# A change to a kernel

A Trainium2 kernel in raw Bass. Each change is traced through the code before it is run; then its result is given, and at the end why.

## The kernel

This version passes the check below. Parts that the changes do not touch are left out, as marked.

~~~python
import concourse.bass as bass
from concourse import mybir
from contextlib import ExitStack
class Steps:
    def __init__(self, eng, sem, i, per, first=0):
        self.eng, self.sem, self.start, self.per, self.n = eng, sem, i * per + first, per, 0
    def did(self, ins):
        self.n += 1
        ins.then_inc(self.sem, 1)
    def link(self, ins):
        self.did(ins)
        self.eng.wait_ge(self.sem, self.start + self.n)
    def end(self):
        assert self.n == self.per, (self.n, self.per)
def gnn_stack(nc, a, out):
    f32, bf16, i32 = mybir.dt.float32, mybir.dt.bfloat16, mybir.dt.int32
    ALU, ACT, AX = mybir.AluOpType, mybir.ActivationFunctionType, mybir.AxisListType.X
    ds = bass.ds
    x_in, src_in, dst_in, w_in = a["x"], a["src"], a["dst"], a["edge_weight"]
    P, F = 128, 128
    N, E = x_in.shape[0], src_in.shape[0]
    NB = -(-N // P)
    NFULL = N // P
    NREST = N - NFULL * P
    NP = NB * P
# ... lines 26 to 29 left out
    S4 = 4
    U = S4 * HU
    G = -(-(E // P + NB) // U)
    T = G * U
    TQ = T // 4
    TP = T + 1 + (P * J - E) // P
    CB = 5
    CH = NB // CB
    CN = CB * P
    BIG = float(2.0 ** 120)
    NG = J // HU
# ... lines 41 to 44 left out
    with ctx:
# ... lines 46 to 54 left out
        relT_dram = [dram("relT_by_src", [T, P], bf16), dram("relT_by_dst", [T, P], bf16)]
# ... lines 56 to 61 left out
        t_k2 = dram("t_k2", [NP, 256])
        t_v2 = dram("t_v2", [NP, 256])
        t_h3 = dram("t_h3", [NP, F])
        x = sb("x_nodes", [P, NB, F])
        acc = sb("acc", [P, NB, 512])
        big = sb("big", [P, NB, 512])
        h2T = sb("h2T", [P, NP])
# ... lines 69 to 77 left out
        def view(base, at, shape, dt=f32):
            n = 1
            for s in shape:
                n *= s
            words = n if dt in (f32, i32) else n // 2
            v = base[:, at:at + words]
            if dt != f32:
                v = v.bitcast(dt)
            if len(shape) == 2:
                v = v.rearrange("p (a b) -> p a b", a=shape[0])
            if len(shape) == 3:
                v = v.rearrange("p (a b c) -> p a b c", a=shape[0], b=shape[1])
            return v
        def carve(at, shape, dt=f32):
            return view(work, at, shape, dt)
        accf = acc[:, :, :].rearrange("p a b -> p (a b)")
        bigf = big[:, :, :].rearrange("p a b -> p (a b)")
# ... lines 95 to 104 left out
        relB = carve(10240, [2, HU * P], bf16)
# ... lines 106 to 188 left out
        hT = carve(1920, [CN])
# ... lines 190 to 192 left out
        ps = ctx.enter_context(nc.psum_tensor("ps", [P, 8, 512], f32))
        psf = ps[:, :, :].rearrange("p a b -> p (a b)")
        psum_blocks = psf[:, 0:NP].rearrange("p (b f) -> p b f", f=P)
# ... lines 196 to 200 left out
        rest = view(accf, 12000, [NB, 4])
        pE = sb("pE", [P, 2, HU, 4])
        zE = sb("zE", [P, 2, HU, 4])
        aS = sb("aS", [P, 2 * HU, 4])
        xl = bigf[:, 0:NP].rearrange("p (b f) -> p b f", f=F)
        q2 = bigf[:, 0:2 * NP].rearrange("p (b f) -> p b f", f=256)
        s2 = bigf[:, 2 * NP:3 * NP].rearrange("p (b f) -> p b f", f=F)
# ... lines 208 to 216 stand in the diff
        bv_part = carve(6528, [512], bf16)
        wlin = h2T[:, 384:512]
        watt = sb("watt", [P, 8])
        blinT = sb("blinT", [P, 1])
        battb = sb("battb", [P, 4])
        wq1 = sb("wq1", [P, 512])
        wk1 = h2T[:, 928:1440]
# ... lines 224 to 227 left out
        bs1T = sb("bs1T", [P, 4])
        bv4 = view(h2T, 2688, [4, 128])[0:12]
        bv12 = sb("bv12", [12, 4, 128], bf16)
        third = sb("third", [12, 4])
        w3 = h2T[:, 1440:1696]
# ... lines 233 to 238 stand in the diff
        w01 = h2T[:, 0:128]
        brow = h2T[:, 128:384].rearrange("p (a b) -> p a b", a=2)
        bf_b = sb("bf_b", [P, 2])
        s_cst = sem("constants_ready")
        s_x = sem("x_loaded")
# ... lines 244 to 251 left out
        s_gate = sem("pool_gate")
# ... lines 253 to 258 left out
        s_relB = [sem("rel_rows0"), sem("rel_rows1")]
        s_dloB = [sem("dlo_rows0"), sem("dlo_rows1")]
        s_gath = [sem(f"gathered{k}") for k in range(S4)]
        s_out = sem("out_written")
        s_wt = sem("weights_loaded")
        s_wT = sem("weights_transposed")
        s_wTe = sem("weights_transposed_copied")
        NWT = 38
        block = ctx.enter_context(nc.Block())
        NLN = 9
# ... lines 269 to 278 stand in the diff
            return t[ds(i * CN, CN), :].rearrange("(b p) f -> p b f", p=P)
        made = {}
        def ph(name):
            if name not in made:
                made[name] = sem(name)
            return made[name]
        rounds = {n: r for r, n in enumerate(("L0h1", "L0h2", "L1C", "L2A", "L2C", "L2D", "L2F", "L3"))}
        rel_rounds = {n: r for r, n in enumerate(("L1", "L1C", "L2A", "L2D"))}
        EARLIER = {"L0h2": 1, "L3": 2, "L2D": 1}
        SHARED = {"L0h1": "sum", "L0h2": "sum", "L3": "sum", "L2A": "dot", "L2D": "dot"}
        RING = {"L0h2": 0, "L1C": 1, "L2A": 2, "L2C": 3, "L2D": 4, "L2F": 5}
        CLOSED = {"L0h1": 1, "L0h2": 2, "L1C": 3, "L2F": 4, "L3": 5}
        KEPT = {"L0h1": 1, "L1C": 2, "L2C": 3}
        SCORED = {"L1": 1, "L2A": 2, "L2D": 3}
        TURNED = {"n0": 0, "n1": CH + 1, "n2": 2 * (CH + 1), "n3": 3 * (CH + 1), "n4": 4 * (CH + 1)}
# ... lines 294 to 301 stand in the diff
            return i * S4 + h
        def nth(name, i, h):
            return EARLIER.get(name, 0) * G * S4 + half_no(i, h)
        def sig(name, what):
            return ph(SHARED.get(name, name) + what)
# ... lines 307 to 309 left out
        def gathered(name, i):
            return (rounds[name] * G + i + 1) * HU * 16
        def rel_count(name, i, h):
            return (rel_rounds[name] * G * 2 + i * 2 + h // 2 + 1) * 16
        def loaded_blocks(engine, o, i, h):
            return [b for c in (0, QU) for b in nc.values_load_multi_w_load_instructions(
                blk[o][0:1, ds(i * U + h * HU + c, QU)], engines=[engine], min_val=0, max_val=NB - 1,
                skip_runtime_bounds_check_because="the sort counts block ends and takes the minimum with NB - 1")[1]]
        def tiles_of(i, h):
            return ds(i * U + h * HU, HU)
        def each_half(eng, half):
            with eng.Fori(0, G) as i:
                for h in range(S4):
                    half(i, h)
# ... lines 324 to 336 left out
        def _(sp):
# ... lines 338 to 346 left out
            def key_rows(o):
                sp.wait_ge(ph("keyT_written"), 16 * o + 16)
                with sp.Fori(0, NG // 2) as i:
                    for s in (0, 1):
                        sp.wait_ge(ph("key_rows_used"), o * NG + i * 2 + s + 1)
                        at = ds(i * 2 * HU + s * HU, HU)
                        sp.dma_start(loB[:, s, :], loT_dram[o][at, :].rearrange("t e -> (t e)").partition_broadcast(P)).then_inc(s_rowsB[s], 16)
# ... lines 354 to 359 left out
            for n, nm in enumerate(("b0", "b1", "fc0", "fc1")):
                v = a["L0_gnn_" + nm]
                v = v if n < 2 else v.rearrange("a b -> (a b)")
                sp.dma_start(brow[:, n // 2, (n % 2) * 64:(n % 2) * 64 + 64], v.partition_broadcast(P)).then_inc(s_w0, 16)
            for n in (0, 1):
                sp.dma_start(bf_b[:, n:n + 1], a[f"L0_gnn_bf{n}"].partition_broadcast(P)).then_inc(s_w0, 16)
# ... lines 366 to 384 left out
            with sp.Fori(0, CH) as i:
                sp.wait_ge(ph("n0_evac"), i + 2)
                sp.dma_start(table_rows(t_v0, i), vs).then_inc(ph("n0_table"), 16)
                sp.wait_ge(ph("n0_table"), i * 16 + 16)
                sp.sem_inc(ph("node_stored"), 1)
# ... lines 390 to 395 left out
            def rel_rows_out(o):
                sp.wait_ge(s_rele, 2 if o == 0 else 3)
                sp.dma_start(relT_dram[o].rearrange("(q r) e -> r q e", q=4), relTs[0:TQ, :, :]).then_inc(s_relw, 16)
                if o == 0:
                    sp.dma_start(dloT_dram.rearrange("(q r) e -> r q e", q=4), dloTs[0:TQ, :, :]).then_inc(s_relw, 16)
            def rel_rows(name, o):
                used = ph("rel_used")
                if name == "L1":
                    sp.sem_inc(used, 2)
                with sp.Fori(0, G) as i:
                    for h in range(S4):
                        sp.wait_ge(used, rel_rounds[name] * G * S4 + half_no(i, h) + 1)
                        rows_h = relT_dram[o][tiles_of(i, h), :].rearrange("t e -> (t e)")
                        sp.dma_start(relB[:, h % 2, :], rows_h.partition_broadcast(P)).then_inc(s_relB[h % 2], 16)
                        if name == "L1":
                            dlo_h = dloT_dram[tiles_of(i, h), :].rearrange("t e -> (t e)")
                            sp.dma_start(dloB[:, h % 2, :], dlo_h.partition_broadcast(P)).then_inc(s_dloB[h % 2], 16)
            def node_table(name, table, tile):
                with sp.Fori(0, CH) as i:
                    sp.wait_ge(ph("node_filled"), FILLED[name] + i + 1)
                    sp.dma_start(table_rows(table, i), tile).then_inc(ph(name + "_table"), 16)
                    sp.wait_ge(ph(name + "_table"), i * 16 + 16)
                    sp.sem_inc(ph("node_stored"), 1)
# ... lines 419 to 421 left out
            sp.dma_start(t_v1.rearrange("(b p) f -> p b f", p=P), acc[:, :, 64:129]).then_inc(ph("v1_table"), 16)
# ... lines 423 to 425 left out
            rel_rows("L1", 0)
# ... lines 427 to 433 left out
            rel_rows("L1C", 1)
            sp.wait_ge(ph("kept"), KEPT["L1C"])
            for i in range(CH):
                sp.wait_ge(ph("node_filled"), FILLED["n2"] + i + 1)
                sp.dma_start(table_rows(t_h2, i), hs2[i % 2]).then_inc(ph("n2_table"), 16)
                sp.wait_ge(ph("n2_table"), i * 16 + 16)
                sp.sem_inc(ph("node_stored"), 1)
# ... lines 441 to 458 stand in the diff
            sp.dma_start(out[NFULL * P:N, :], x[0:NREST, NFULL, :]).then_inc(s_out, 16)
            sp.wait_ge(s_out, 32)
        @block.gpsimd
        def _(pool):
# ... lines 463 to 475 left out
            def gate(s, n):
                pool.wait_ge(s, n)
                pool.sem_inc(s_gate, 1)
            def scatter(o):
                def slots(i, h, free):
                    if free:
                        pool.wait_ge(s_sc[h], (o * (NG // NS) + i) * HU * 16)
                        pool.sem_inc(s_gate, 1)
                    pool.wait_ge(ph("rows_ready"), o * NG + i * NS + h + 1)
                    pool.sem_inc(s_gate, 1)
                    j = i * NS * HU + h * HU
                    at = slice(h * HU, (h + 1) * HU)
                    nc.gpsimd.tensor_copy(sc_idx[:, at], rowI[o][:, ds(j, HU)]).then_inc(s_cp, 1)
                    nc.gpsimd.tensor_copy(sc_rec[o][:, at, :], recE[o][:, ds(j, HU), :]).then_inc(s_cp, 1)
# ... lines 490 to 512 left out
            def gathers(name, o, table, width, landing):
                r = rounds[name]
                if name in RING and RING[name] == 0:
                    pool.sem_inc(ph("ring_free"), S4)
                def slots(i, h, again):
                    if again:
                        pool.wait_ge(s_gath[h], (r * G + i) * HU * 16)
                        pool.sem_inc(s_gate, 1)
                    nc.gpsimd.tensor_copy(idx_slot[:, h * HU:(h + 1) * HU],
                                          rec[o][:, tiles_of(i, h), 0].bitcast(i32)).then_inc(ph("indices"), 1)
# ... lines 523 to 540 left out
                with pool.Fori(1, G - 1) as i:
                    for h in range(S4):
                        half(i, h, (i, h + 1) if h < S4 - 1 else (i + 1, 0), True)
                for h in range(S4):
                    half(G - 1, h, (G - 1, h + 1) if h < S4 - 1 else None, True)
            gate(s_filled, 32)
            scatter(0)
            gate(s_rec, 16)
            gate(ph("n0_table"), CH * 16)
            gate(ph("rows_ready"), 2 * NG)
            gathers("L0h1", 0, t_v0, 128, ring)
            gate(ph("v1_table"), 16)
            gathers("L0h2", 0, t_v1, 65, ring)
            scatter(1)
            gate(ph("pos_written"), 16)
# ... lines 556 to 558 left out
                    bass.IndirectOffsetOnAxis(ap=node_pos[:, b:b + 1], axis=0)).then_inc(ph("node_values"), 16)
            gate(ph("xl_table"), 32)
            gathers("L1C", 1, t_xl, 140, ring140)
            gate(ph("n2_table"), 16 * CH)
            gate(ph("stage_free"), FREE["n2"])
# ... lines 564 to 573 stand in the diff
            gathers("L3", 1, t_h3, F, ring)
        @block.vector
        def _(dve):
            V = nc.vector
            flow = Steps(dve, ph("flow"), 0, 0)
            link = flow.link
            def bc(v, n):
                return v.unsqueeze(len(v.shape)).to_broadcast(list(v.shape) + [n])
            link(V.memset(kI, NP))
            link(V.memset(oI, NP))
# ... lines 584 to 641 left out
            def rows_of_edges(o):
# ... lines 643 to 653 left out
                def mask(i, s):
                    g = o * NG + i * 2 + s
                    dve.wait_ge(ph("compared"), g + 1)
                    V.tensor_tensor(earlier[:, s, :].rearrange("p (k e) -> p k e", e=P), psf[:, s * 1024:s * 1024 + HU * P].rearrange("p (k e) -> p k e", e=P),
                                    lower.unsqueeze(1).to_broadcast([P, HU, P]), ALU.mult).then_inc(ph("masked"), 1)
                def then(i, s):
# ... lines 660 to 674 left out
                    V.scalar_tensor_tensor(rowI[o][:, ds(i * 2 * HU + s * HU, HU)], low_, float(TP), high_, ALU.mult, ALU.add).then_inc(ph("rows_ready"), 1)
# ... lines 676 to 708 left out
            def sweep_one_hots(name, o, weighted):
                def half(i, h):
                    dve.wait_ge(sig(name, "_product"), nth(name, i, h) + 1)
                    s = h % 2
                    at = slice(s * HU, (s + 1) * HU)
                    if weighted:
                        one_hots(ohm[:, at, :], o, i, h).then_inc(sig(name, "_plain"), 1)
                        dve.wait_ge(sig(name, "_plain"), nth(name, i, h) + 1)
                        w = rec[o][:, tiles_of(i, h), 2:3].to_broadcast([P, HU, P])
                        V.tensor_tensor(oh[:, at, :], ohm[:, at, :], w, ALU.mult).then_inc(sig(name, "_onehot"), 1)
                    else:
                        one_hots(oh[:, at, :], o, i, h).then_inc(sig(name, "_onehot"), 1)
# ... lines 721 to 733 left out
            with dve.Fori(0, CH) as i:
                s = Steps(dve, ph("node_dve"), i, NLN, DONE["n0"])
                dve.wait_ge(ph("node_turned"), TURNED["n0"] + i + 1)
                layer_norm(s, x[:, ds(i * CB, CB), :], lambda: dve.wait_ge(ph("node_root"), ROOTS["n0"] + i + 1))
# ... lines 738 to 748 left out
            dve.wait_ge(ph("n0_table"), 16 * CH)
# ... lines 750 to 797 left out
            with dve.Fori(0, CH) as i:
                s = Steps(dve, ph("node_dve"), i, N1, DONE["n1"])
                dve.wait_ge(ph("node_turned"), TURNED["n1"] + i + 1)
                layer_norm(s, x[:, ds(i * CB, CB), :], lambda: dve.wait_ge(ph("node_root"), ROOTS["n1"] + i + 1))
                s.link(V.tensor_scalar(hs, hs, 0.0, None, ALU.max))
                dve.wait_ge(ph("node_mm"), MM["n1"] + i + 1)
# ... lines 804 to 806 left out
                pa = psf[:, 3072:3072 + CB * 8].rearrange("p (b f) -> p b f", f=8)
# ... lines 808 to 824 left out
            def scores_first(i, h):
# ... lines 826 to 830 left out
                dve.wait_ge(ph("L1_onehot"), half_no(i, h) + 1)
                dve.sem_inc(ph("rel_used"), 1)
                hi = ohhi1[:, s, :].rearrange("p (k b) -> p k b", b=26)[:, :, 0:NB]
                V.tensor_tensor(hi, bc(dhiF[:, tiles_of(i, h)], NB),
                                bval[:, 0:NB].unsqueeze(1).to_broadcast([P, HU, NB]), ALU.is_equal).then_inc(ph("L1_high"), 1)
# ... lines 836 to 927 left out
            def looked_up(name, i, h):
                v = looked[:, h % 2, :].rearrange("p (k f) -> p k f", f=4)
                dve.wait_ge(sig(name, "_looked"), half_no(i, h) + 3)
                V.tensor_reduce(v, ps[:, 7, 0:HU * 12].rearrange("p (k c f) -> p k f c", c=3, f=4), AX,
                                ALU.add).then_inc(ph(name + "_read"), 1)
                dve.wait_ge(ph(name + "_read"), half_no(i, h) + 2)
                return v
            def messages_first(i, h):
                s = h % 2
                dve.wait_ge(ph("L1C_looked"), half_no(i, h) + 1)
                rel_one_hots("L1C", i, h, ohTb[:, s, :]).then_inc(ph("rel_used"), 1)
                dve.wait_ge(ph("L1C_product"), half_no(i, h) + 1)
                one_hots(oh[:, s * HU:(s + 1) * HU, :], 1, i, h).then_inc(ph("L1C_onehot"), 1)
            def messages(i, h):
# ... lines 942 to 950 left out
                dve.wait_ge(ph("L1C_exp"), half_no(i, h) + 1)
# ... lines 952 to 965 left out
            dve.sem_inc(ph("node_stored"), 1)
            def norm_n2(i):
                s = Steps(dve, ph("node_dve"), i, N2, DONE["n2"])
                if i >= 2:
                    dve.wait_ge(ph("node_turned"), TURNED["n2"] + i)
                    dve.wait_ge(ph("node_stored"), STORED["n2"] + i)
                layer_norm(s, x[:, i * CB:(i + 1) * CB, :], lambda: dve.wait_ge(ph("node_root"), ROOTS["n2"] + i + 1), hs2[i % 2])
                s.link(V.tensor_scalar(hs2[i % 2], hs2[i % 2], 0.0, None, ALU.max))
                dve.sem_inc(ph("node_filled"), 1)
                s.end()
            def keep_n2(i):
# ... lines 977 to 980 left out
                V.tensor_tensor(node1[:, i * CB:(i + 1) * CB, 0:4], ps[:, 7, 0:CB * 4].rearrange("p (b f) -> p b f", f=4),
                                qk_rows[:, :, F].unsqueeze(1).to_broadcast([P, CB, 4]), ALU.add).then_inc(ph("n2_evac"), 1)
# ... lines 983 to 987 left out
            dve.wait_ge(ph("n2_evac"), CH * (CB + 1))
            link(V.tensor_copy(rest, node1[:, :, 0:4]))
            split(link, [node12[:, :, c, :] for c in range(3)], rest)
            dve.sem_inc(ph("stage_free"), 1)
            def scores_l2a(i, h, nxt):
# ... lines 993 to 1016 left out
                V.tensor_tensor(alpha[:, tiles_of(i, h), :], aS[:, sl, :], pl, ALU.add).then_inc(sig("L2A", "_scored"), 1)
            def one_hots_l2a(i, h):
                s = h % 2
                dve.wait_ge(sig("L2A", "_looked"), half_no(i, h) + 1)
                rel_one_hots("L2A", i, h, ohTq[:, s, :])
                rel_one_hots("L2A", i, h, ohT[:, s, :]).then_inc(ph("rel_used"), 1)
            def with_next(eng, half):
                with eng.Fori(0, G - 1) as i:
                    for h in range(S4):
                        half(i, h, (i, h + 1) if h < S4 - 1 else (i + 1, 0))
                for h in range(S4):
                    half(G - 1, h, (G - 1, h + 1) if h < S4 - 1 else None)
            one_hots_l2a(0, 0)
            with_next(dve, scores_l2a)
            dve.wait_ge(sig("L2A", "_scored"), G * S4 + 2)
# ... lines 1032 to 1043 left out
            def values_l2c(i, h, nxt):
                s = h % 2
                m = half_no(i, h)
                blocks = loaded_blocks(mybir.EngineType.DVE, 1, i, h)
                def add(k):
                    dve.wait_ge(ph("L2C_product"), m * HU + k + 1 + 4)
                    part = acc[:, ds(blocks[k], 1), :]
                    V.tensor_tensor(part, part, ps[:, k % 4, :].unsqueeze(1), ALU.add).then_inc(ph("L2C_added"), 1)
# ... lines 1052 to 1061 left out
                    dve.wait_ge(ph("L2C_added"), m * HU + k + 4)
                    add(k)
            link(V.tensor_scalar(flags, bc(deg[1][:, :], 12), 0.0, None, ALU.is_gt))
            dve.sem_inc(ph("flags_ready"), 1)
            weighted_one_hots(0, 0)
# ... lines 1067 to 1092 stand in the diff
            def scores_l2d(i, h, nxt):
                s = h % 2
                m = nth("L2D", i, h)
                sl = slice(s * HU, (s + 1) * HU)
                def total(k):
                    dve.wait_ge(sig("L2D", "_multiplied"), m * HU + k + 5)
                    V.tensor_reduce(aS[:, s * HU + k, 0:2], ps[:, k % 4, 0:2 * P].rearrange("p (h c) -> p h c", h=2), AX,
                                    ALU.add).then_inc(sig("L2D", "_reduced"), 1)
                dve.wait_ge(s_gath[h], gathered("L2D", i))
                for k in range(HU):
                    dve.wait_ge(sig("L2D", "_q"), m * HU + k + 1)
                    q = ps[:, k % 4, 0:2 * P]
                    V.tensor_tensor(q, q, ring256[:, h * HU + k, :], ALU.mult).then_inc(sig("L2D", "_multiplied"), 1)
                    if k > 0:
                        total(k - 1)
                    if k == 3 and nxt:
                        one_hots_l2d(*nxt)
                total(HU - 1)
                dve.sem_inc(ph("ring_free"), 1)
# ... lines 1112 to 1118 stand in the diff
            dve.wait_ge(ph("sm_back"), 6)
            link(V.memset(zero_b, 0.0))
            dve.sem_inc(ph("sums_zero"), 1)
            def mix(i, h):
                s = h % 2
                m = half_no(i, h)
                dve.wait_ge(ph("L2F_product"), m + 1)
                one_hots(ohv[:, s * HU:(s + 1) * HU, :], 1, i, h).then_inc(ph("L2F_onehot"), 1)
                V.tensor_copy(relw[:, s, :, 1:3], alpha[:, tiles_of(i, h), 0:2]).then_inc(ph("L2F_weights"), 1)
# ... lines 1128 to 1135 left out
            each_half(dve, mix)
            dve.wait_ge(ph("closed"), CLOSED["L2F"])
            link(V.tensor_tensor(x[:, :, :], x[:, :, :], psum_blocks, ALU.add))
            link(V.tensor_tensor(x[:, :, :], x[:, :, :], s2, ALU.add))
# ... lines 1140 to 1145 left out
            dve.sem_inc(ph("node_stored"), 1)
            with dve.Fori(0, CH) as i:
                s = Steps(dve, ph("node_dve"), i, N3, DONE["n3"])
                part = ds(i * CB, CB)
                dve.wait_ge(ph("node_turned"), TURNED["n3"] + i + 1)
                dve.wait_ge(ph("node_stored"), STORED["n3"] + i + 1)
                layer_norm(s, x[:, part, :], lambda: dve.wait_ge(ph("node_root"), ROOTS["n3"] + i * 2 + 1))
                s.link(V.tensor_scalar(hs, hs, 0.0, None, ALU.max))
                layer_norm(s, hs, lambda: dve.wait_ge(ph("node_root"), ROOTS["n3"] + i * 2 + 2))
# ... lines 1155 to 1157 left out
                dve.sem_inc(ph("node_filled"), 1)
                s.link(V.tensor_tensor(x[:, part, :], x[:, part, :], rows3[:, 2:3, :].to_broadcast([P, CB, F]), ALU.add))
                dve.wait_ge(ph("node_mm"), MM["n3"] + i + 1)
# ... lines 1161 to 1164 left out
            dve.sem_inc(ph("stage_free"), 1)
# ... lines 1166 to 1170 left out
            with dve.Fori(0, CH) as i:
                s = Steps(dve, ph("node_dve"), i, 2, DONE["n4"])
                part = ds(i * CB, CB)
                dve.wait_ge(ph("node_turned"), TURNED["n4"] + i + 1)
                s.link(V.tensor_tensor(hs, acc[:, part, 0:F], bc(sums[:, part, 3], F), ALU.mult))
                dve.wait_ge(ph("node_mm"), MM["n4"] + i + 1)
# ... lines 1177 to 1181 left out
        def _(act):
            A = nc.scalar
            act.sem_inc(ph("counts_kept"), 2)
            def keep_counts(o):
                act.wait_ge(ph("keyT_turned"), o + 1)
                A.activation(loTs[0:JQ, :, :].rearrange("p q e -> p (q e)"), ps[0:JQ, 7, :], ACT.Copy).then_inc(ph("keyT_copied"), 1)
                with act.Fori(0, NG // 2) as i:
                    for s in (0, 1):
                        act.wait_ge(ph("counted"), o * NG + i * 2 + s + 3)
                        A.activation(counts[:, :, ds(i * 2 * HU + s * HU, HU)],
                                     ps[:, 4 + s, 0:HU * NB].rearrange("p (k b) -> p b k", b=NB), ACT.Copy).then_inc(ph("counts_kept"), 1)
            def high_bases(o):
                act.wait_ge(ph("bases"), o + 1)
                with act.Fori(0, NG // 2) as i:
                    for s in (0, 1):
                        act.wait_ge(ph("found"), o * NG + i * 2 + s + 1)
                        A.activation(base_hi[:, s, :].rearrange("p (k b) -> p k b", b=NB), bases_of(i, s),
                                     ACT.Copy).then_inc(ph("base_high"), 1)
# ... lines 1200 to 1202 left out
            act.sem_inc(ph("node_stored"), 1)
            with act.Fori(0, CH) as i:
                act.wait_ge(ph("node_dve"), DONE["n0"] + i * NLN + VAR)
                A.activation(st[:, 32:32 + CB], st[:, 24:24 + CB], ACT.Sqrt).then_inc(ph("node_root"), 1)
                act.wait_ge(ph("node_turned"), TURNED["n0"] + i + 2)
                act.wait_ge(ph("node_mm"), MM["n0"] + i + 1)
                A.activation(hT, psf[:, 0:CN], ACT.Copy).then_inc(ph("node_hT"), 1)
                act.wait_ge(ph("node_mm"), MM["n0"] + i + 2)
                act.wait_ge(ph("node_stored"), STORED["n0"] + i + 1)
                A.activation(vs.rearrange("p b f -> p (b f)"), psf[:, 1024:1024 + CN], ACT.Copy).then_inc(ph("n0_evac"), 1)
# ... lines 1213 to 1216 left out
            A.activation(relTs[0:TQ, :, :].rearrange("p q e -> p (q e)"), ps[0:TQ, 7, :], ACT.Copy).then_inc(s_rele, 1)
            act.wait_ge(s_relp, 2)
            A.activation(dloTs[0:TQ, :, :].rearrange("p q e -> p (q e)"), ps[0:TQ, 6, :], ACT.Copy).then_inc(s_rele, 1)
            act.wait_ge(s_w0, 128)
            for hop in (0, 1):
                act.wait_ge(ph("l0e_sum"), hop + 1)
                A.activation(l0_small[:, 4, 0:NB], l0_small[:, 3, 0:NB], ACT.Sigmoid,
                             bias=bf_b[:, hop:hop + 1]).then_inc(ph("l0e_gate"), 1)
# ... lines 1225 to 1229 left out
            A.activation(w3T[:, :, :].rearrange("p a b -> p (a b)"), ps[:, 5, 0:256], ACT.Copy).then_inc(s_wTe, 1)
# ... lines 1231 to 1237 left out
            A.activation(qk_rows[:, 3, :], ps[:, 6, 129:258], ACT.Copy).then_inc(s_wTe, 1)
            act.sem_inc(ph("n1_xlT"), 1)
            with act.Fori(0, CH) as i:
                act.wait_ge(ph("node_dve"), DONE["n1"] + i * (NLN + 3) + VAR)
                A.activation(st[:, 32:32 + CB], st[:, 24:24 + CB], ACT.Sqrt).then_inc(ph("node_root"), 1)
                act.wait_ge(ph("node_turned"), TURNED["n1"] + i + 2)
                act.wait_ge(ph("n1_xlT"), i + 1)
                A.activation(hT, psf[:, 0:CN], ACT.Copy).then_inc(ph("node_hT"), 1)
                act.wait_ge(ph("n1_xlT"), i + 2)
                A.activation(xlT, psf[:, 2048:2048 + CN], ACT.Identity, bias=blinT[:, 0:1]).then_inc(ph("n1_xlTe"), 1)
            def softmax(n, H, show, factor=1.0):
                act.wait_ge(ph("sm_keys_turned"), n + 1)
                A.activation(keyR[0:TQ, :], ps[0:TQ, 4, :], ACT.Copy).then_inc(ph("sm_keys_copied"), 1)
                act.wait_ge(ph("sm_ends_turned"), n + 1)
                A.activation(rows[0:H, 0, 0:TQ], ps[0:H, 5, 0:TQ], ACT.Copy)
                A.activation(rows[0:H, 1, 0:TQ], ps[0:H, 5, P:P + TQ], ACT.Copy).then_inc(ph("sm_ends_copied"), 1)
# ... lines 1254 to 1256 left out
                if not show:
                    for h in range(H):
                        act.wait_ge(ph("sm_returned"), (0, 0, 4)[n] + h + 1)
                        A.activation(alpha[:, :, h].rearrange("p (r q) -> p q r", q=4),
                                     ps[:, h, 0:T].rearrange("p (q r) -> p q r", q=4), ACT.Copy, scale=factor).then_inc(ph("sm_back"), 1)
# ... lines 1262 to 1264 left out
            A.activation(relTs[0:TQ, :, :].rearrange("p q e -> p (q e)"), ps[0:TQ, 7, :], ACT.Copy).then_inc(s_rele, 1)
            def exp_l1c(i, h):
                act.wait_ge(ph("L1C_dve"), half_no(i, h) * 5 + 3)
                A.activation(pE[:, h % 2, :, 0:4], zE[:, h % 2, :, :], ACT.Exp).then_inc(ph("L1C_exp"), 1)
            each_half(act, exp_l1c)
            for i in range(CH):
                act.wait_ge(ph("node_dve"), DONE["n2"] + i * N2 + VAR)
                A.activation(st[:, 32:32 + CB], st[:, 24:24 + CB], ACT.Sqrt).then_inc(ph("node_root"), 1)
                act.wait_ge(ph("node_turned"), TURNED["n2"] + i + 2)
                A.activation(h2T[:, i * CN:(i + 1) * CN], psf[:, 0:CN], ACT.Copy).then_inc(ph("node_hT"), 1)
            def sum_heads(i, h):
# ... lines 1276 to 1278 left out
                for k in range(HU):
                    act.wait_ge(sig("L2A", "_multiplied"), m * HU + k + 5)
                    for hd in (2, 3):
                        q = prod[:, k % 4, hd * P:(hd + 1) * P]
                        ins = A.activation(q, q, ACT.Copy, accum_out=aS[:, s * HU + k, hd:hd + 1])
                    ins.then_inc(ph("L2A_summed"), 1)
            act.sem_inc(sig("L2A", "_scored"), 2)
            each_half(act, sum_heads)
            softmax(1, 4, False)
            def weigh_heads(i, h):
                s = h % 2
                m = half_no(i, h)
                act.wait_ge(ph("L2C_weights"), m * 2 + 2)
                act.wait_ge(ph("L2C_plain"), m + 1)
                for k in range(HU):
                    act.wait_ge(ph("L2C_product"), m * HU + k + 1)
                    for hd in range(1, 4):
                        ins = A.activation(ohw[:, k % 4, hd * P:(hd + 1) * P], ohm[:, s * HU + k, :], ACT.Copy,
                                           scale=relw[:, s, k, 1 + hd:2 + hd])
                    ins.then_inc(ph("L2C_scaled"), 1)
            each_half(act, weigh_heads)
            def keep_flags(i):
                act.wait_ge(ph("n2b_fl"), i + 1)
                A.activation(flT[0:12, i % 2, :], psf[0:12, 1024:1024 + CN], ACT.Copy).then_inc(ph("n2b_flT"), 1)
            act.wait_ge(ph("kept"), KEPT["L2C"])
            keep_flags(0)
            for i in range(CH):
# ... lines 1306 to 1312 stand in the diff
            def scale_l2f(i, h):
                s = h % 2
                m = half_no(i, h)
                act.wait_ge(ph("L2F_weights"), m + 1)
                act.wait_ge(s_gath[h], gathered("L2F", i))
                for k in range(HU):
                    act.wait_ge(ph("L2F_taken"), m * HU + k + 1)
                    A.activation(mixed[:, k % 4, :], ring256[:, h * HU + k, 0:F], ACT.Copy,
                                 scale=relw[:, s, k, 1:2]).then_inc(ph("L2F_scaled"), 1)
            each_half(act, scale_l2f)
# ... lines 1323 to 1325 left out
            with act.Fori(0, CH) as i:
                for n in (0, 1):
                    act.wait_ge(ph("node_dve"), DONE["n3"] + i * (2 * NLN + 4) + n * NLN + VAR)
                    A.activation(st[:, 32:32 + CB], st[:, 24:24 + CB], ACT.Sqrt).then_inc(ph("node_root"), 1)
                act.wait_ge(ph("node_turned"), TURNED["n3"] + i + 2)
                act.wait_ge(ph("node_mm"), MM["n3"] + i)
                A.activation(hT, psf[:, 0:CN], ACT.Copy).then_inc(ph("node_hT"), 1)
            with act.Fori(0, CH) as i:
                act.wait_ge(ph("node_turned"), TURNED["n4"] + i + 2)
                act.wait_ge(ph("node_mm"), MM["n4"] + i)
                A.activation(hT, psf[:, 0:CN], ACT.Copy).then_inc(ph("node_hT"), 1)
        @block.tensor
        def _(pe):
# ... lines 1339 to 1359 left out
            def find(o):
                def compare(i, s):
# ... lines 1362 to 1364 left out
                    for k in range(HU):
                        at = s * 1024 + k * P
# ... lines 1367 to 1369 left out
                def add_up(i, s):
# ... lines 1371 to 1374 left out
                    for k in range(HU):
                        to = ps[:, 4 + s, k * NB:(k + 1) * NB]
# ... lines 1377 to 1381 left out
                end = NG // 2 - 1
# ... lines 1383 to 1398 left out
            def sweep_sums(name, o, width, degrees=False):
# ... lines 1400 to 1403 left out
                def half(i, h):
                    blocks = loaded_blocks(mybir.EngineType.PE, o, i, h)
# ... lines 1406 to 1429 left out
            with pe.Fori(0, CH) as i:
                pe.wait_ge(ph("node_dve"), DONE["n0"] + i * NLN + NLN)
# ... lines 1432 to 1434 left out
                pe.wait_ge(ph("node_hT"), HT["n0"] + i + 1)
# ... lines 1436 to 1472 left out
            pe.wait_ge(ph("node_turned"), TURNED["n1"] + 1)
# ... lines 1474 to 1481 left out
            for h in range(4):
                at = ps[:, 7, h * 129:(h + 1) * 129] if h < 3 else ps[:, 6, 0:129]
                M.matmul(at, wqT[:, h, :], wkT[:, h, :], start=True, stop=True)
            for h in range(4):
                at = ps[:, 5, h * 129:(h + 1) * 129] if h < 3 else ps[:, 6, 129:258]
# ... lines 1487 to 1489 left out
            with pe.Fori(0, CH) as i:
                pe.wait_ge(ph("node_dve"), DONE["n1"] + i * (NLN + 3) + NLN)
                transposes().then_inc(ph("node_turned"), 1)
                pe.wait_ge(ph("node_hT"), HT["n1"] + i + 1)
# ... lines 1494 to 1501 left out
            def score(i, h):
                s = h % 2
                m = half_no(i, h)
                blocks = loaded_blocks(mybir.EngineType.PE, 0, i, h)
                pe.wait_ge(ph("L1_onehot"), m + 1)
                pe.wait_ge(ph("L1_picked"), m + 1)
                for k in range(HU):
                    bank, at = 2 * s + k // 4, (k % 4) * 104
# ... lines 1510 to 1544 left out
            def look_up(name, i, h, blocks, one_hots):
                pe.wait_ge(ph("rel_used"), rel_rounds[name] * G * S4 + half_no(i, h) + 3)
                pe.wait_ge(ph(name + "_read"), half_no(i, h) + 1)
# ... lines 1548 to 1564 left out
            def sums_c(i, h):
                m = half_no(i, h)
                blocks = blocks_of(1, i, h)
# ... lines 1568 to 1578 left out
            for i in range(CH):
                pe.wait_ge(ph("node_dve"), DONE["n2"] + i * N2 + NLN)
                if i:
                    pe.wait_ge(ph("node_hT"), HT["n2"] + i)
# ... lines 1583 to 1585 left out
                pe.wait_ge(ph("node_hT"), HT["n2"] + i + 1)
# ... lines 1587 to 1592 left out
            pe.wait_ge(ph("stage_free"), FREE["n2"])
# ... lines 1594 to 1598 left out
            def queries_l2a(i, h):
                s = h % 2
                m = half_no(i, h)
                blocks = blocks_of(1, i, h)
                pe.wait_ge(ph("rel_used"), rel_rounds["L2A"] * G * S4 + m + 3)
                for k in range(HU):
                    pe.wait_ge(sig("L2A", "_multiplied"), m * HU + k + 1)
                    M.matmul(ps[:, k % 4, :].unsqueeze(1), ohT[:, s, k * P:(k + 1) * P], big[:, ds(blocks[k], 1), :],
                             start=True, stop=True).then_inc(sig("L2A", "_q"), 1)
                look_up("L2A", i, h, blocks, ohTq)
            each_half(pe, queries_l2a)
# ... lines 1610 to 1613 left out
            def values_l2c(i, h):
                m = half_no(i, h)
# ... lines 1616 to 1620 left out
                    M.matmul(ps[:, k % 4, :], ring[:, h * HU + k, :], ohw[:, k % 4, :], start=True, stop=True).then_inc(ph("L2C_product"), 1)
                pe.wait_ge(ph("L2C_product"), m * HU + HU + 4)
                pe.sem_inc(ph("ring_free"), 1)
            each_half(pe, values_l2c)
            def turn_flags(i):
# ... lines 1626 to 1635 stand in the diff
                for h in range(4):
                    if h > 1:
                        pe.wait_ge(ph("n2b_h1"), i * 4 + h - 1)
                    by_nodes(2048 - 1024 * (h % 2),
                             [(wv1[:, h * P:(h + 1) * P],
                               lambda c, w: acc[:, i * CB + c // P:i * CB + (c + w) // P, h * P:(h + 1) * P]),
                              (ws1[:, h * P:(h + 1) * P], lambda c, w: h2T[:, i * CN + c:i * CN + c + w]),
                              (bv12[:, h, :], lambda c, w: flT[0:12, i % 2, c:c + w])]).then_inc(ph("n2b_o"), 1)
                pe.wait_ge(ph("n2b_h1"), i * 4 + 4)
                if i + 1 < CH:
# ... lines 1646 to 1658 stand in the diff
                blocks = blocks_of(1, i, h)
                pe.wait_ge(ph("rel_used"), rel_rounds["L2D"] * G * S4 + half_no(i, h) + 3)
                for k in range(HU):
                    pe.wait_ge(sig("L2D", "_reduced"), m * HU + k + 1)
                    last = M.matmul(ps[:, k % 4, 0:256].unsqueeze(1), ohT[:, s, k * P:(k + 1) * P], q2[:, ds(blocks[k], 1), :],
                                    start=True, stop=True)
# ... lines 1665 to 1671 stand in the diff
            pe.sem_inc(ph("L2F_product"), 2)
            pe.sem_inc(ph("L2F_taken"), 4)
            open_sums(7, True)
            def sums_f(i, h):
                m = half_no(i, h)
                blocks = blocks_of(1, i, h)
                pe.wait_ge(ph("L2F_onehot"), m + 1)
                for k in range(HU):
                    pe.wait_ge(ph("L2F_mixed"), m * HU + k + 1)
                    M.matmul(psum_blocks[:, ds(blocks[k], 1), :], ohv[:, (h % 2) * HU + k, :], mixed[:, k % 4, :].unsqueeze(1),
# ... lines 1682 to 1684 left out
            each_half(pe, sums_f)
            open_sums(7, False).then_inc(ph("closed"), 1)
            with pe.Fori(0, CH) as i:
                pe.wait_ge(ph("node_dve"), DONE["n3"] + i * (2 * NLN + 4) + 2 * NLN + 1)
                transposes().then_inc(ph("node_turned"), 1)
                pe.wait_ge(ph("node_hT"), HT["n3"] + i + 1)
# ... lines 1691 to 1693 left out
            with pe.Fori(0, CH) as i:
                pe.wait_ge(ph("node_dve"), DONE["n4"] + i * 2 + 1)
                transposes().then_inc(ph("node_turned"), 1)
                pe.wait_ge(ph("node_hT"), HT["n4"] + i + 1)
# ... lines 1698 to 1714 left out
~~~

## The check

Each version is built for the chip and then run in the instruction-level simulator with its race detector on. The run must end, and the outputs must be finite and agree with the reference within bounds. A version can fail by a data race, a semaphore race, a deadlock, NaN or inf, wrong values, a read of memory that it has not written, or a refusal by the build. The simulator fills memory that was never written with NaN and refuses most reads of bytes that still belong to an earlier tile.

## Change 1, to the kernel above

~~~diff
--- before.py
+++ after.py
@@ -208,9 +208,8 @@
         kv = bigf[:, 3 * NP:3 * NP + CB * 512].rearrange("p (b f) -> p b f", f=512)
         xlT = carve(3200, [CN])
         qT = carve(3840, [2, CN])
-        h1T = carve(2560, [4, CN])
         flT = carve(5120, [2, CN], bf16)
-        wl2 = carve(7552, [4, 896])
+        wk2 = carve(7552, [4, 256])
         rec_s_words = rec[0][:, :, :].rearrange("p t w -> p (t w)")
         bl2 = rec_s_words[:, 0:896]
         flags = rec_s_words[:, 896:896 + 12 * NB].rearrange("p (b f) -> p b f", f=12)
@@ -233,6 +232,8 @@
         wqT = carve(4608, [4, P])
         wkT = view(h2T, 1696, [4, 129])
         qk_w = wq1
+        wq2 = [view(wq1, 0, [2, 256]), view(bigf, 3 * NP + CB * 512, [2, 256])]
+        wvs2 = view(h2T, 0, [4, 384])
         qk_b = sb("qk_b", [P, 4])
         w3T = sb("w3T", [P, 2, 128])
         rows3 = sb("rows3", [P, 4, 128])
@@ -269,10 +270,9 @@
         VAR = 6
         N1 = NLN + 3
         N2 = NLN
-        N2B = 3 * CB
         N3 = 2 * NLN + 4
         DONE, at_ = {}, 0
-        for stage, per in (("n0", NLN), ("n1", N1), ("n2", N2), ("n2b", N2B), ("n3", N3), ("n4", 2)):
+        for stage, per in (("n0", NLN), ("n1", N1), ("n2", N2), ("n3", N3), ("n4", 2)):
             DONE[stage] = at_
             at_ += CH * per
         def table_rows(t, i):
@@ -294,8 +294,8 @@
         ROOTS = {"n0": 0, "n1": CH, "n2": 2 * CH, "n3": 3 * CH}
         HT = {"n0": 0, "n1": CH, "n2": 2 * CH, "n3": 3 * CH, "n4": 4 * CH}
         MM = {"n0": 0, "n1": CH + 1, "n3": 2 * CH + 1, "n4": 3 * CH + 1}
-        STORED = {"n0": 0, "n2": CH + 1, "n2b": 2 * CH + 2, "n3": 3 * CH + 3}
-        FILLED = {"n2": 0, "n2b": CH, "n3": 2 * CH}
+        STORED = {"n0": 0, "n2": CH + 1, "n2b": 2 * CH + 2, "late": 3 * CH + 3, "n3": 3 * CH + 3 + G}
+        FILLED = {"n2": 0, "n2b": CH, "late": 2 * CH, "n3": 2 * CH + G}
         FREE = {"n2": 1, "n2b": 2, "n3": 3}
         ROOTD = float(F) ** -0.5
         def half_no(i, h):
@@ -441,18 +441,41 @@
             sp.wait_ge(ph("stage_free"), FREE["n2"])
             rel_rows("L2A", 1)
             sp.wait_ge(ph("scored"), SCORED["L2A"])
-            for n, (c, nm) in enumerate(((0, "q"), (256, "k"), (512, "v"), (768, "s"))):
+            sp.dma_start(wk2, a["L2_gnn_Wk2"].rearrange("(h p) f -> p h f", p=P)).then_inc(ph("wl2"), 16)
+            for n in (0, 1):
+                sp.dma_start(wq2[n], a["L2_gnn_Wq2"][n * 256:n * 256 + 256, :].rearrange("(h p) f -> p h f", p=P)).then_inc(ph("wl2"), 16)
+            for c, nm in ((0, "q"), (256, "k"), (512, "v"), (768, "s")):
                 w = 128 if nm == "s" else 256
-                sp.dma_start(wl2[:, :, c:c + w], a[f"L2_gnn_W{nm}2"].rearrange("(h p) f -> p h f", p=P)).then_inc(ph("wl2"), 16)
                 sp.dma_start(bl2[:, c:c + w], a[f"L2_gnn_b{nm}2"].partition_broadcast(P)).then_inc(ph("wl2"), 16)
-            with sp.Fori(0, CH) as i:
+            for i in range(CH):
                 sp.wait_ge(ph("node_filled"), FILLED["n2b"] + i + 1)
-                sp.dma_start(table_rows(t_k2, i), kv[:, :, 0:256]).then_inc(ph("n2b_table"), 16)
-                sp.dma_start(table_rows(t_v2, i), kv[:, :, 256:512]).then_inc(ph("n2b_table"), 16)
-                sp.wait_ge(ph("n2b_table"), i * 32 + 32)
+                sp.dma_start(table_rows(t_k2, i), kv[:, :, 256 * (i % 2):256 * (i % 2) + 256]).then_inc(ph("n2b_table"), 16)
+                sp.wait_ge(ph("n2b_table"), i * 16 + 16)
                 sp.sem_inc(ph("node_stored"), 1)
             sp.wait_ge(ph("stage_free"), FREE["n2b"])
-            rel_rows("L2D", 1)
+            def rel_row_l2d(i, h):
+                sp.wait_ge(ph("rel_used"), rel_rounds["L2D"] * G * S4 + half_no(i, h) + 1)
+                rows_h = relT_dram[1][tiles_of(i, h), :].rearrange("t e -> (t e)")
+                sp.dma_start(relB[:, h % 2, :], rows_h.partition_broadcast(P)).then_inc(s_relB[h % 2], 16)
+            def values_out(i, blocks):
+                sp.wait_ge(ph("node_filled"), FILLED["late"] + i + 1)
+                sp.sem_inc(s_gate, 1)
+                sp.dma_start(t_v2[ds(i * 2 * P, blocks * P), :].rearrange("(b p) f -> p b f", p=P),
+                             kv[:, 0:blocks, 256:512]).then_inc(ph("v2_table"), 16)
+                sp.wait_ge(ph("v2_table"), i * 16 + 16)
+                sp.sem_inc(ph("node_stored"), 1)
+            rel_row_l2d(0, 0)
+            rel_row_l2d(0, 1)
+            sp.dma_start(wvs2[:, :, 0:256], a["L2_gnn_Wv2"].rearrange("(h p) f -> p h f", p=P)).then_inc(ph("wl2"), 16)
+            sp.dma_start(wvs2[:, :, 256:384], a["L2_gnn_Ws2"].rearrange("(h p) f -> p h f", p=P)).then_inc(ph("wl2"), 16)
+            for h in (2, 3):
+                rel_row_l2d(0, h)
+            with sp.Fori(1, G) as i:
+                for h in range(S4):
+                    rel_row_l2d(i, h)
+                    if h == 1:
+                        values_out(i - 1, 2)
+            values_out(G - 1, NB - 2 * (G - 1))
             node_table("n3", t_h3, vs)
             sp.wait_ge(ph("final"), 1)
             sp.dma_start(out[0:NFULL * P, :].rearrange("(b p) f -> p b f", p=P), x[:, 0:NFULL, :]).then_inc(s_out, 16)
@@ -564,10 +587,11 @@
             gathers("L2A", 1, t_h2, F, ring)
             gate(ph("scored"), SCORED["L2A"])
             gathers("L2C", 1, t_h2, F, ring)
-            gate(ph("n2b_table"), 32 * CH)
+            gate(ph("n2b_table"), 16 * CH)
             gate(ph("stage_free"), FREE["n2b"])
             gathers("L2D", 1, t_k2, 256, ring256)
             gate(ph("scored"), SCORED["L2D"])
+            gate(ph("v2_table"), 16 * G)
             gathers("L2F", 1, t_v2, 256, ring256)
             gate(ph("n3_table"), 16 * CH)
             gate(ph("stage_free"), FREE["n3"])
@@ -1067,26 +1091,35 @@
             with_next(dve, values_l2c)
             dve.wait_ge(ph("L2C_added"), G * U + 4)
             dve.sem_inc(ph("kept"), 1)
-            dve.wait_ge(ph("wl2"), 128)
+            dve.wait_ge(ph("wl2"), 112)
             link(V.tensor_scalar(bl2[:, 0:256], bl2[:, 0:256], ROOTD, None, ALU.mult))
             dve.sem_inc(ph("node_stored"), 1)
             for i in range(CH):
-                s = Steps(dve, ph("node_dve"), i, N2B, DONE["n2b"])
                 for b in range(CB):
-                    dve.wait_ge(ph("n2b_mm"), (i * CB + b) + 1)
-                    if b == 0:
-                        dve.wait_ge(ph("node_stored"), STORED["n2b"] + i + 1)
-                    pa, pb = ps[:, 6 * ((i * CB + b) % 2), :], ps[:, 6 * ((i * CB + b) % 2) + 1, :]
-                    s.did(V.scalar_tensor_tensor(q2[:, ds(i * CB + b, 1), :], pa[:, 0:256].unsqueeze(1), ROOTD, bl2[:, 0:256].unsqueeze(1),
-                                                 ALU.mult, ALU.add))
-                    s.did(V.tensor_tensor(kv[:, b, 0:256], pa[:, 256:512], bl2[:, 256:512], ALU.add))
-                    s.did(V.tensor_tensor(kv[:, b, 256:512], pb[:, 0:256], bl2[:, 512:768], ALU.add))
-                    V.tensor_tensor(s2[:, ds(i * CB + b, 1), :], pb[:, 256:384].unsqueeze(1), bl2[:, 768:896].unsqueeze(1),
+                    n = i * CB + b
+                    dve.wait_ge(ph("n2b_mm"), n + 1)
+                    if b == 0 and i >= 2:
+                        dve.wait_ge(ph("node_stored"), STORED["n2b"] + i)
+                    V.tensor_tensor(kv[:, b, 256 * (i % 2):256 * (i % 2) + 256], ps[:, 6 * (n % 2), 0:256], bl2[:, 256:512],
                                     ALU.add).then_inc(ph("n2b_evac"), 1)
                 dve.wait_ge(ph("n2b_evac"), i * CB + CB + 2)
                 dve.sem_inc(ph("node_filled"), 1)
-                s.end()
             dve.sem_inc(ph("stage_free"), 1)
+            for n in range(NB):
+                dve.wait_ge(ph("n2b_mm"), NB + n + 1)
+                V.scalar_tensor_tensor(q2[:, n, :], ps[:, 4 + n % 4, 0:256], ROOTD, bl2[:, 0:256], ALU.mult, ALU.add).then_inc(ph("n2b_evac"), 1)
+            dve.wait_ge(ph("n2b_evac"), 2 * NB + 2)
+            dve.sem_inc(ph("q2_ready"), 1)
+            def late_values(i, n):
+                dve.wait_ge(ph("late_mm"), i * 2 + n + 1)
+                if n == 0:
+                    dve.wait_ge(ph("node_stored"), STORED["late"] + i)
+                V.tensor_tensor(kv[:, n, 256:512], ps[:, 4 + n, 0:256], bl2[:, 512:768], ALU.add)
+                V.tensor_tensor(s2[:, ds(i * 2 + n, 1), :], ps[:, 4 + n, 256:384].unsqueeze(1), bl2[:, 768:896].unsqueeze(1),
+                                ALU.add).then_inc(ph("late_evac"), 1)
+            def late_filled(i, blocks):
+                dve.wait_ge(ph("late_evac"), i * 2 + blocks + 2)
+                dve.sem_inc(ph("node_filled"), 1)
             def one_hots_l2d(i, h):
                 dve.wait_ge(sig("L2D", "_looked"), nth("L2D", i, h) + 1)
                 rel_one_hots("L2D", i, h, ohT[:, h % 2, :]).then_inc(ph("rel_used"), 1)
@@ -1112,7 +1145,17 @@
                 dve.wait_ge(sig("L2D", "_reduced"), m * HU + HU + 4)
                 V.tensor_copy(alpha[:, tiles_of(i, h), 0:2], aS[:, sl, 0:2]).then_inc(sig("L2D", "_scored"), 1)
             one_hots_l2d(0, 0)
-            with_next(dve, scores_l2d)
+            with dve.Fori(0, G - 1) as i:
+                for h in range(S4):
+                    scores_l2d(i, h, (i, h + 1) if h < S4 - 1 else (i + 1, 0))
+                    if h % 2:
+                        late_values(i, h // 2)
+                late_filled(i, 2)
+            for h in range(S4):
+                scores_l2d(G - 1, h, (G - 1, h + 1) if h < S4 - 1 else None)
+                if h == 1:
+                    late_values(G - 1, 0)
+                    late_filled(G - 1, 1)
             dve.wait_ge(sig("L2D", "_scored"), 2 * G * S4 + 2)
             dve.sem_inc(ph("scored"), 1)
             softmax(2, 1, 2, False)
@@ -1306,7 +1349,8 @@
                 for h in range(4):
                     act.wait_ge(ph("n2b_o"), i * 4 + h + 1)
                     at = 2048 - 1024 * (h % 2)
-                    A.activation(h1T[:, h, :], psf[:, at:at + CN], ACT.Relu, bias=bs1T[:, h:h + 1]).then_inc(ph("n2b_h1"), 1)
+                    A.activation(acc[:, i * CB:(i + 1) * CB, h * P:(h + 1) * P], psf[:, at:at + CN].rearrange("p (b f) -> p b f", f=P),
+                                 ACT.Relu, bias=bs1T[:, h:h + 1]).then_inc(ph("n2b_h1"), 1)
                 if i + 1 < CH:
                     keep_flags(i + 1)
             softmax(2, 2, False, 0.5)
@@ -1626,10 +1670,14 @@
                 for b in range(CB):
                     last = M.transpose(psf[0:12, 1024 + b * P:1024 + (b + 1) * P], flags[:, i * CB + b, :], ident[:, :])
                 last.then_inc(ph("n2b_fl"), 1)
+            def by_heads(n, to, weights):
+                for h in range(4):
+                    last = M.matmul(to, acc[:, n, h * P:(h + 1) * P], weights(h), start=h == 0, stop=h == 3)
+                return last
             pe.wait_ge(ph("flags_ready"), 1)
             pe.wait_ge(ph("kept"), KEPT["L2C"])
             turn_flags(0)
-            pe.wait_ge(ph("wl2"), 128)
+            pe.wait_ge(ph("wl2"), 112)
             pe.sem_inc(ph("n2b_evac"), 2)
             for i in range(CH):
                 pe.wait_ge(ph("n2b_flT"), i + 1)
@@ -1646,13 +1694,20 @@
                     turn_flags(i + 1)
                 for b in range(CB):
                     pe.wait_ge(ph("n2b_evac"), i * CB + b + 1)
-                    first_bank = 6 * ((i * CB + b) % 2)
-                    for h in range(4):
-                        M.matmul(ps[:, first_bank, :], h1T[:, h, b * P:(b + 1) * P], wl2[:, h, 0:512], start=h == 0, stop=h == 3)
-                    for h in range(4):
-                        last = M.matmul(ps[:, first_bank + 1, 0:384], h1T[:, h, b * P:(b + 1) * P], wl2[:, h, 512:896], start=h == 0, stop=h == 3)
-                    last.then_inc(ph("n2b_mm"), 1)
+                    by_heads(i * CB + b, ps[:, 6 * ((i * CB + b) % 2), 0:256], lambda h: wk2[:, h, :]).then_inc(ph("n2b_mm"), 1)
+            for n in range(NB):
+                if n >= 4:
+                    pe.wait_ge(ph("n2b_evac"), NB + 2 + n - 3)
+                by_heads(n, ps[:, 4 + n % 4, 0:256], lambda h: wq2[h // 2][:, h % 2, :]).then_inc(ph("n2b_mm"), 1)
+            pe.wait_ge(ph("q2_ready"), 1)
             pe.wait_ge(ph("stage_free"), FREE["n2b"])
+            pe.sem_inc(ph("late_evac"), 2)
+            def late(i, n):
+                pe.wait_ge(ph("late_evac"), i * 2 + n + 1)
+                for h in range(4):
+                    last = M.matmul(ps[:, 4 + n, 0:384], acc[:, ds(i * 2 + n, 1), h * P:(h + 1) * P].rearrange("p a b -> p (a b)"), wvs2[:, h, :],
+                                    start=h == 0, stop=h == 3)
+                last.then_inc(ph("late_mm"), 1)
             def queries_l2d(i, h):
                 s = h % 2
                 m = nth("L2D", i, h)
@@ -1665,7 +1720,16 @@
                     last.then_inc(sig("L2D", "_q"), 1)
                 pe.wait_ge(sig("L2D", "_q"), m * HU + HU)
                 pe.sem_inc(sig("L2D", "_looked"), 1)
-            each_half(pe, queries_l2d)
+            pe.wait_ge(ph("wl2"), 144)
+            with pe.Fori(0, G - 1) as i:
+                for h in range(S4):
+                    queries_l2d(i, h)
+                    if h % 2 == 0:
+                        late(i, h // 2)
+            for h in range(S4):
+                queries_l2d(G - 1, h)
+                if h == 0:
+                    late(G - 1, 0)
             softmax(2, 2, False)
             pe.wait_ge(ph("sums_zero"), 3)
             pe.wait_ge(ph("sm_back"), 6)
~~~

### Trace

**Step 1. Hunks in order.**
- Views: `h1T` and `wl2` go. `wk2` sits at work 7552, `wq2` in `wq1` and at bigf `3 * NP + CB * 512`, `wvs2` in `h2T` words 0 to 1535.
- Constants: `N2B` and `DONE["n2b"]` go. `STORED` and `FILLED` gain "late", and n3 shifts by G.
- SP: new weight loads on `wl2` (thresholds 112 and 144), a k-only table store in alternating halves of `kv`, and `values_out` inside the L2D row loop.
- Pool: gate on `n2b_table` is 16·CH, plus a gate on `v2_table`.
- DVE: k evacuation from bank 0 or 6, q evacuation from banks 4 to 7, and `late_values` from banks 4 and 5.
- ACT: relu output goes into `acc`.
- PE: `by_heads` for k, then for q, and `late` between L2D queries.

**Step 2. Sizes.** NB is not printed as a number. The view `"p (k b) -> p k b", b=26` cut to NB, with CB = 5 dividing NB, suggests NB = 25, CH = 5 and NP = 3200. The tail `late_values(G - 1, 0)` with `late_filled(G - 1, 1)` then needs 25 − 2(G−1) = 1, so G = 13. bigf has 12800 words. `kv` covers 9600 to 12159, and `wq2[1]` covers 12160 to 12671, inside it. `wk2` covers 7552 to 8575, within the old `wl2` range and clear of `relB` at 10240. `wvs2` needs 1536 of 3200 words.

**Step 3. Are the weights loaded before use, and over free bytes?** The first loads are wk2 16, wq2 32 and four biases 64, which is 112. That matches `wait_ge(ph("wl2"), 112)` on DVE and PE. Two more make 144, awaited by PE before the L2D loop. The later two are issued after `stage_free`, which DVE raises after evacuations that depend on PE matmuls issued after PE's own 112 wait, so they cannot meet a 112 wait early. The same chain puts the `wvs2` write after the last `ws1` matmul that reads `h2T`. The load into bigf 12160 follows `scored` for L2A, the printed reader of `big`.

**Step 4. Does relu into `acc` clobber an operand?** Head h's `by_nodes` reads only `h * P:(h + 1) * P` of group i. ACT writes that same slice after `n2b_o` reaches i·4+h+1. PE reads it back after `pe.wait_ge(ph("n2b_h1"), i * 4 + 4)`. Other heads use other columns, so this is ordered both ways.

**Step 5. `node_stored` and the halves of `kv`.** ACT adds 1, n0 adds 5, DVE 1, n2 5, DVE 1: 13 before n2b. At i = 2 the wait is 12 + 2 = 14, so store 0 is done before half 0 is rewritten. At i = 4 it is 16, so store 2 is done. After n2b the count is 18 = `STORED["late"]`, so `late_values(0, 0)` waits for all k stores. Trip i needs 18 + i, which is `values_out(i - 1)`. n3's first wait is 18 + 13 + 1, met by the last `values_out` and one DVE increment. The `FILLED` bases 5, 10 and 23 follow the same additions.

**Step 6. PSUM in the k loop.** Blocks alternate between banks 0 and 6 through `6 * ((i * CB + b) % 2)`. PE adds 2 to `n2b_evac`, and block n waits for n + 1, which means n − 1 evacuations, blocks 0 to n − 2. Block 0 waits for 1, which the initial 2 meets. Block 12 waits for 13, so block 10 has left bank 0. Block 24 waits for 25, so blocks 0 to 22 are evacuated. Within the loop, each bank is free when rewritten.

**Step 7. Does the new q loop enter free banks?** It writes `ps[:, 4 + n % 4, 0:256]`, and its only guard is `if n >= 4`. Between the k loop and this loop PE has no wait. Banks 4 and 5 (n = 0, 1) last held `by_nodes` output, and `n2b_h1` at i·4+4 covers their ACT reads. Bank 7 (n = 3) has no printed reader in the k phase.

Bank 6 (n = 2) last held k block 23. Its reader is `V.tensor_tensor(kv[:, b, ...], ps[:, 6 * (n % 2), 0:256], ...)`, whose increment takes `n2b_evac` from 25 to 26. The latest PE wait was 25, at block 24. So PE may run block 24 in bank 0, q0 in bank 4, q1 in bank 5 and then q2 in bank 6 while DVE has not read block 23.

**Step 8. Can another edge order it?** `n2b_h1` was awaited before the last five k blocks. `q2_ready` comes after the q loop. The q matmul at n = 4 waits for 25 + 2 + 1 = 28, too late for n = 2. PE order alone says nothing of DVE. The parity of NB does not rescue it: with an even count, block NB − 1 is in bank 6 and is equally unawaited. The bytes are the same, columns 0 to 255, so this is a write over an unread value as well as a bank conflict. The Trainium skill's PSUM page says that hardware neither arbitrates nor stalls when TensorE writes a bank and quadrant that VectorE is reading, and that the access must be guarded by semaphore.

**Step 9. The rest of the q loop.** From n = 4 the wait is NB + 2 + n − 3, so q block n − 4 has left its bank. DVE's `n2b_mm` at NB + n + 1 selects the right matmul, and 2·NB + 2 closes all evacuations before `q2_ready`. The L2D queries in banks 0 to 3 and `late` in 4 and 5 begin after that.

**Step 10. The late loop.** `late(i, n)` waits for 2i + n + 1 with 2 initial, so the previous user of the same bank is evacuated. DVE meets `late_mm` after scores 1 and 3, and PE issues late after queries 0 and 2, so PE is ahead. SP issues the rows of halves 0 and 1 before `values_out(i - 1)`. DVE reaches `late_filled(i - 1)` with only row (i, 0) needed, and `late_values(i, 0)` needs only that earlier store. No cycle appears. `v2_table` reaches 16·13 before the L2F gathers.

**Step 11. What is not seen.** The bodies of `by_nodes`, `softmax`, and the ring layout are left out. They cannot add a wait between the last k matmul and q2.

**Step 12. Weighing.** One fault stands: the bank 6 write by the third q matmul against the DVE read of k block 23, unordered on every schedule. If DVE happens to be quick, the values could still come out right, but a race detector works from the missing order. The forecast is a data race in PSUM, reported before any output is compared.

Verdict before the run: it fails with a data race (chance of passing: 6 in 100).

### Result

The version was refused by the build.

~~~text
AssertionError: a register-held lhsT / LDWEIGHTS address is not supported with float32 operands
  line 1776, in kernel: gnn_stack(nc, args, out)
  line 1381, in gnn_stack: @block.tensor
  line 1728, in _: late(i, h // 2)
  line 1708, in late: last = M.matmul(ps[:, 4 + n, 0:384], acc[:, ds(i * 2 + n, 1), h * P:(h + 1) * P].rearrange("p a b -> p (a b)"), wvs2[:, h, :],
~~~

## Trying a fix

The message refuses a float32 stationary operand at a register-held address. Line 1708 in `late` passes `acc[:, ds(i * 2 + n, 1), ...]` as lhsT, and line 1728 calls it inside `pe.Fori`, so `i` is a register. `by_heads` indexes with a Python integer and is allowed. The change moved relu into `acc` and added `late`. A repair must supply a fixed stationary address: ACT, with no printed work in L2D, can copy each 512-word block into `wq1`, free once `q2_ready` is raised. Unrolling PE's loop would instead repeat its block register loads. Separately, steps 7 and 8 hold: block 24 waits for `n2b_evac` 25, but block 23's evacuation makes 26, so q2 enters bank 6 unordered. Waiting for NB + 2 mends that.

~~~diff
--- before.py
+++ after.py
@@ -1354,4 +1354,9 @@
                 if i + 1 < CH:
                     keep_flags(i + 1)
+            act.wait_ge(ph("q2_ready"), 1)
+            for n in range(NB):
+                if n:
+                    act.wait_ge(ph("late_mm"), n)
+                A.activation(wq1[:, :], acc[:, n, :], ACT.Copy).then_inc(ph("n2b_h1"), 1)
             softmax(2, 2, False, 0.5)
             def scale_l2f(i, h):
@@ -1696,4 +1701,5 @@
                     pe.wait_ge(ph("n2b_evac"), i * CB + b + 1)
                     by_heads(i * CB + b, ps[:, 6 * ((i * CB + b) % 2), 0:256], lambda h: wk2[:, h, :]).then_inc(ph("n2b_mm"), 1)
+            pe.wait_ge(ph("n2b_evac"), NB + 2)
             for n in range(NB):
                 if n >= 4:
@@ -1705,6 +1711,7 @@
             def late(i, n):
                 pe.wait_ge(ph("late_evac"), i * 2 + n + 1)
+                pe.wait_ge(ph("n2b_h1"), i * 2 + n + 4 * CH + 1)
                 for h in range(4):
-                    last = M.matmul(ps[:, 4 + n, 0:384], acc[:, ds(i * 2 + n, 1), h * P:(h + 1) * P].rearrange("p a b -> p (a b)"), wvs2[:, h, :],
+                    last = M.matmul(ps[:, 4 + n, 0:384], wq1[:, h * P:(h + 1) * P], wvs2[:, h, :],
                                     start=h == 0, stop=h == 3)
                 last.then_inc(ph("late_mm"), 1)
~~~

The late matmuls now have a fixed stationary address. PE waits for copy j through `n2b_h1` at 4 * CH + j + 1, and ACT waits for `late_mm` at j before overwriting `wq1`, so both directions are ordered and no cycle arises. `q2_ready` covers the q weights' last read. The bank 6 wait removes the traced race. Risks are left-out users of `wq1` or `n2b_h1`, and scratch under the early bigf load. These seem less likely than a pass. Chance of passing: 72 in 100.

The patched version passed the check.

The run confirms that the build accepts the copied lhsT and that the order passes the check. It does not test the NB + 2 wait alone, and the patched version was not run on a chip. The patch cures the fault for the check and keeps the late values. NB + 1 would cover block 23, so NB + 2 also holds q0 to q3 behind block 24's evacuation, which none of them needs. One `wq1` buffer keeps the next copy behind the current matmuls; `wq2[1]`'s words could be a second only if the left-out lines, the ring layout among them, leave them free during L2D. The try's sentence that a repair must supply a fixed stationary address is too strict: the message names float32 operands only, so it does not rule out a narrower dtype, which would round the values.

## Why change 1 failed

The builder refuses float32 operands with a register-held LDWEIGHTS address; the rule comes from the message. Before the change the relu output was `h1T`, read as `h1T[:, h, b * P:(b + 1) * P]` with Python numbers. `queries_l2d` puts its register-held `q2[:, ds(blocks[k], 1), :]` in the moving place.

The second fault has its own rule: a PE write into a PSUM bank must be ordered, by a wait or a chain of waits, after DVE's last read of the same bank and quadrant, since PE's own order says nothing of DVE.

On a chip. The build refuses this version, so no program exists and nothing reaches a chip.

The trace in hindsight. Step 10 missed the fault. It traced only the semaphores of `late` and never asked whether `acc[:, ds(i * 2 + n, 1), ...]` may be a stationary operand; Step 4 likewise looked at `acc` for ordering alone. The printed code showed the contrast: the rest of the change keeps `acc` weights at Python-number blocks, and the register-held block slices in the other printed matmuls are moving operands or outputs. That contrast invites the question; the refusal itself is stated only by the message.

Steps 7 and 8 hold by the code, but no run of the failing version tests them, since the build stopped first. The patched version adds a wait there, and no run tested it alone. Step 12's "One fault stands" is false: the code has two. Its forecast of a data race was wrong, because the build refusal came before any race could be reported.

To carry over. When a change gives a matmul an lhsT slice whose address depends on a register, a loop's or a loaded one, check whether the operands are float32: the builder refuses that, while register-held moving operands and outputs appear in the passing kernel.
